# A change to a kernel

A Trainium2 kernel in Tile. Each change is traced through the code before it is run; then its result is given, and at the end why.

## The inputs

From the reference program:

~~~python
kernel_name = 'mk_flamingo_gated_d4_seqx_r8_aca9c9'
~~~

The reference program's inputs, by name, type and shape:

~~~text
x: float32 [16, 128, 128]
ctx_768: float32 [16, 77, 96]
g_xattn: float32 [4]
g_ffn: float32 [4]
L0_xattn_wq: float32 [128, 128]
L0_xattn_bq: float32 [128]
L0_xattn_wk: float32 [96, 128]
L0_xattn_bk: float32 [128]
L0_xattn_wv: float32 [96, 128]
L0_xattn_bv: float32 [128]
L0_xattn_wo: float32 [128, 128]
L0_xattn_bo: float32 [128]
L0_ffn_uzman_embeddings: float32 [8, 128]
L0_ffn_W1: float32 [8, 128, 512]
L0_ffn_b1: float32 [8, 512]
L0_ffn_W2: float32 [8, 512, 128]
L0_ffn_b2: float32 [8, 128]
L0_ffn_onbellek_durumu: float32 [8]
L1_xattn_Wq: float32 [128, 1024]
L1_xattn_Wk: float32 [96, 1024]
L1_xattn_Wv: float32 [96, 1024]
L1_xattn_Wo: float32 [1024, 128]
L1_xattn_bo: float32 [128]
L1_ffn_gate_w: float32 [128, 8]
L1_ffn_gate_b: float32 [8]
L1_ffn_expert_w: float32 [8, 128, 128]
L1_ffn_expert_b: float32 [8, 128]
L2_xattn_Wq: float32 [128, 128]
L2_xattn_bq: float32 [128]
L2_xattn_Wk: float32 [96, 128]
L2_xattn_bk: float32 [128]
L2_xattn_Wv: float32 [96, 128]
L2_xattn_bv: float32 [128]
L2_ffn_rms_w: float32 [128]
L2_ffn_gate_w: float32 [8, 128]
L2_ffn_W1: float32 [8, 128, 512]
L2_ffn_b1: float32 [8, 512]
L2_ffn_W2: float32 [8, 512, 128]
L2_ffn_b2: float32 [8, 128]
L3_xattn_Wq: float32 [128, 128]
L3_xattn_bq: float32 [128]
L3_xattn_Wk: float32 [96, 128]
L3_xattn_bk: float32 [128]
L3_xattn_Wv: float32 [96, 128]
L3_xattn_bv: float32 [128]
L3_xattn_Wo: float32 [128, 128]
L3_xattn_bo: float32 [128]
L3_ffn_W_fc: float32 [512, 128]
L3_ffn_ln_w: float32 [512]
L3_ffn_ln_b: float32 [512]
L3_ffn_W_proj: float32 [128, 512]
~~~

## The kernel

This version passes the check below. Parts that the changes do not touch are left out, as marked.

~~~python
from bisect import insort
from contextlib import ExitStack
import numpy as np
import concourse.bass as bass
import concourse.tile as tile
from concourse import mybir
from concourse._compat import with_exitstack
from concourse.ap import dram_disjoint_views
from concourse.masks import make_identity, make_upper_triangular
F32 = mybir.dt.float32
I32 = mybir.dt.int32
AF = mybir.ActivationFunctionType
# ... lines 13 to 15 left out
P = 128
B, S, D = 16, 128, 128
SK, DC = 77, 96
KP = 112
GB = 4
NG = B // GB
GT = GB * S
# ... lines 23 to 29 stand in the diff
TMAX = 2 * NT - 1
WX = 2 * HID + NC + D
LN_EPS = 1e-5
RMS_EPS = 1e-6
_WIDTHS = [
# ... lines 35 to 37 left out
    ("full", NT - 1), ("first", NE), ("later", NE), ("nth", TMAX),
# ... lines 39 to 44 left out
def _split(side):
    out, inside = [], None
    for w in side.replace("(", " ( ").replace(")", " ) ").split():
# ... lines 48 to 52 left out
        elif inside is not None:
            inside.append(w)
        else:
            out.append([w])
    return out
class Tile_:
    def __init__(self, tag, shape, dtype, name, nth):
        self.tag, self.shape, self.dtype, self.name, self.nth = tag, tuple(shape), dtype, name, nth
        self.free = int(np.prod(shape[1:]))
        self.users, self.seen, self.real, self.slot = [], [], None, None
class View:
    def __init__(self, base, calls, at, p0, fixed=None):
        self.base, self.calls, self.at, self.p0, self.fixed = base, calls, at, p0, fixed
    @property
    def shape(self):
        return self.at.shape
    def __getitem__(self, key):
        key = key if isinstance(key, tuple) else (key,)
        p0 = self.p0
        if isinstance(key[0], slice):
            p0 += key[0].indices(self.at.shape[0])[0]
        return View(self.base, [*self.calls, ("get", key)], self.at[key], p0)
    def rearrange(self, pattern, **sizes):
        left, right = (_split(s) for s in pattern.split("->"))
        known = dict(sizes)
        for names, n in zip(left, self.at.shape):
            free = [a for a in names if a not in known]
            rest = n // int(np.prod([known[a] for a in names if a in known]))
            for a in free:
                known[a] = rest
        names = [a for g in left for a in g]
        at = self.at.reshape([known[a] for a in names])
        at = at.transpose([names.index(a) for g in right for a in g])
        at = at.reshape([int(np.prod([known[a] for a in g])) for g in right])
        fixed = self.region() if self.base.tag == "dram" else None
        return View(self.base, [*self.calls, ("turn", pattern, sizes)], at, self.p0, fixed)
    def to_broadcast(self, shape):
        return View(self.base, [*self.calls, ("wide", shape)], np.broadcast_to(self.at, shape), self.p0)
    def region(self):
        if self.fixed is not None:
            return self.fixed
        got = np.zeros(self.base.free, np.uint8)
        got[self.at[0].ravel()] = 1
        return self.p0, self.p0 + self.at.shape[0], int.from_bytes(np.packbits(got).tobytes(), "big")
    def made(self):
        v = self.base.real
        for c in self.calls:
            if c[0] == "get":
                v = v[c[1]]
            elif c[0] == "turn":
                v = v.rearrange(c[1], **c[2])
            else:
                v = v.to_broadcast(c[1])
        return v
def _real(v):
    return v.made() if isinstance(v, View) else v
# ... lines 109 to 111 left out
class Op:
    def __init__(self, n, engines, us, after, order, size):
        self.n, self.engines, self.us, self.after, self.order = n, engines, us, after, order
# ... lines 115 to 120 stand in the diff
        self.nth, self.work, self.full = 0, 0.0, True
    def run(self, t, us, dense):
        while us > 1e-9:
            k = int(t / self.LONG)
            while self.nth < k:
                share = self.work / self.LONG
                self.full = share >= (self.FEW if self.full else self.MANY)
                self.nth, self.work = self.nth + 1, 0.0
            speed = 1.0 if self.full else 0.5
            part = min(us, max((k + 1) * self.LONG - t, 1e-6) * speed)
            us -= part
            t += part / speed
            self.work += part / speed * dense
        return t
class Program:
# ... lines 136 to 141 stand in the diff
        for e in ("tensor", "vector", "scalar", "gpsimd", "sync"):
            setattr(self, e, _Engine(self, e))
        self.either = _Engine(self, "vector", "scalar")
        self.spare = _Engine(self, "vector", "gpsimd")
    def tile(self, shape, dtype, tag, name=None, real=None):
        nth = self.count.get(tag, 0)
        self.count[tag] = nth + 1
        self.slots.setdefault(tag, 2 if tag[:2] in ("g_", "r_") and tag[-1] == "8" else 1)
        t = Tile_(tag, shape, dtype, name, nth)
        t.real = real
# ... lines 152 to 158 stand in the diff
            op.engines = engines
        else:
            op = Op(len(self.ops), engines, us, landing, len(self.ops) + self.shift, size)
# ... lines 162 to 168 stand in the diff
                t = v.base
                p0, p1, mask = v.region()
                kept = []
                for other, q0, q1, m, w, g in t.seen:
                    hit = p0 < q1 and q0 < p1 and mask & m
                    if hit and (w or is_write) and other is not op and (g is None or g != group):
                        op.deps.add(other.n)
                    if not (is_write and group is None and p0 <= q0 and q1 <= p1 and m & ~mask == 0):
                        kept.append((other, q0, q1, m, w, g))
                kept.append((op, p0, p1, mask, is_write, group))
                t.seen = kept
                if t.real is None and t not in op.tiles:
                    op.tiles.append(t)
                    t.users.append(op)
        return op
    class _Joined:
        def __init__(self, prog, us):
            self.prog, self.us = prog, us
        def __enter__(self):
            p = self.prog
            op = Op(len(p.ops), None, [0.0], 0.0, len(p.ops) + p.shift, 0)
            p.ops.append(op)
            p.joined = op
        def __exit__(self, *_):
            if self.us is not None:
                self.prog.joined.us = [self.us]
                self.prog.joined.dense = min(1.0, self.prog.joined.streamed / self.us)
            self.prog.joined = None
    def together(self, us=None):
        return self._Joined(self, us)
    def forward(self, order, ahead, bias, busy):
        ops = self.ops
        weigh = dict.fromkeys(("tensor", "scalar", "gpsimd", "sync"), 0.0)
        weigh["vector"] = busy
# ... lines 203 to 209 stand in the diff
            op.left = len(op.deps)
            for t in op.tiles:
                if t.users[0] is op:
                    t.slot, t.left = None, len(t.users)
        for n in order:
            for t in ops[n].tiles:
                if t.slot is None:
                    t.slot, t.nth = -1, len(unplaced.setdefault(t.tag, []))
                    unplaced[t.tag].append(t.nth)
        ready = set()
        def get_ready(op):
            op.when = []
            for e in op.engines:
                ends = [
                    x.end + (self.LAG[x.engine] if x.engine != e or x.after else 0.0)
                    for x in (ops[d] for d in op.deps)
                ]
                op.when.append(max(ends, default=0.0))
# ... lines 228 to 231 left out
        def place(op, keep):
            at, got, mine = 0.0, [], {}
            for t in op.tiles:
# ... lines 235 to 239 left out
                if len(frees) - len(k) <= (self.reserve.get(t.tag, 1) if older and keep else 0):
                    return None
                when, i = frees[len(k)]
                k.append(t.nth)
                at = max(at, when)
                got.append((t, i))
            return at, got
        while len(out) < len(ops):
            best = None
            for keep in (True, False):
                for n in ready:
                    op = ops[n]
# ... lines 252 to 257 stand in the diff
                            t += self.LOAD
                        cost = us * weigh[e] + bias * (op.pos - oldest)
                        if best is not None and (t + cost if keep else op.pos) > best[0][0]:
                            continue
                        if got is None:
                            got = place(op, keep)
                        if got is None:
                            break
                        if op.pos > oldest + ahead and got[1] and keep:
                            if not any(x.left == 1 and x.slot >= 0 for x in op.tiles):
                                break
                        t = max(t, got[0])
                        key = (t + cost, op.pos) if keep else (op.pos, t)
                        if best is None or key < best[0]:
                            best = (key, op, e, t, got[1], us)
                if best is not None:
                    break
            if best is None:
                return None
            _, op, e, t, got, us = best
            op.engine, op.start = e, t
            op.end = clock.run(t, us, op.dense) if e == "tensor" else t + us
            free[e] = op.end
            if e in op.port:
# ... lines 282 to 287 stand in the diff
            for tl, i in got:
                tl.slot = i
                spaces[tl.tag].remove(next(x for x in spaces[tl.tag] if x[1] == i))
                unplaced[tl.tag].remove(tl.nth)
            ready.discard(op.n)
            out.append(op.n)
            for m in self.back[op.n]:
                ops[m].left -= 1
                if not ops[m].left:
                    get_ready(ops[m])
            for tl in op.tiles:
                tl.left -= 1
                if not tl.left:
                    when = max(u.end + self.LAG[u.engine] for u in tl.users)
                    insort(spaces[tl.tag], (when, tl.slot))
            while oldest < len(ops) and ops[order[oldest]].end is not None:
                oldest += 1
        return max(op.end for op in ops)
    def backward(self):
        ops = self.ops
        free = dict.fromkeys(("tensor", "vector", "scalar", "gpsimd", "sync"), 0.0)
        left = [len(b) for b in self.back]
# ... lines 310 to 312 left out
        for _ in ops:
            n = min(ready, key=lambda n: (max(when[n], free[ops[n].engine]), -ops[n].end, -n))
            op = ops[n]
            us = op.us[op.engines.index(op.engine)]
# ... lines 317 to 326 left out
        return sorted(range(len(ops)), key=lambda n: (-ends[n], n))
# ... lines 328 to 334 left out
        for _ in range(rounds):
# ... lines 336 to 344 left out
        for op, (op.start, op.end, op.engine) in zip(ops, times):
# ... lines 346 to 348 left out
        return sorted(ops, key=lambda op: (op.start, op.n))
    def emit(self, pools):
        order = self.arrange()
        with self.tc.manual_schedule():
            for op in order:
                for t in (t for t in op.tiles if t.real is None):
                    t.real = pools(t.tag).tile(
                        list(t.shape), t.dtype, tag=f"{t.tag}_{t.slot}", name=t.name
                    )
                engine = getattr(self.nc, op.engine)
# ... lines 359 to 361 left out
def n_of(v):
    return int(np.prod(v.shape[1:]))
class _Engine:
    def __init__(self, prog, *names):
        self.prog, self.names = prog, names
    def __getattr__(self, what):
        def recorded(*args, group=None, covers=None, **kw):
            every = [*args, *kw.values()]
            outs = [kw["out"]] if "out" in kw else [args[0]]
            if kw.get("accum_out") is not None:
                outs.append(kw["accum_out"])
            offsets = [v.ap for v in every if isinstance(v, Rows)]
            views = [v for v in every if isinstance(v, View)] + [v for v in offsets]
            writes = [v for v in outs if isinstance(v, View)]
            reads = [v for v in views if not any(v is w for w in writes)]
            def call(engine):
                f = what
                if f == "copy_any":
                    f = "copy" if engine is self.prog.nc.scalar else "tensor_copy"
                done = {
                    k: bass.IndirectOffsetOnAxis(ap=_real(v.ap), axis=0) if isinstance(v, Rows) else _real(v)
                    for k, v in kw.items()
                }
                getattr(engine, f)(*(_real(a) for a in args), **done)
            if covers is not None:
# ... lines 387 to 396 stand in the diff
                if e == "gpsimd" and "dma" not in what
                or e == "vector" and two and all(v.base.tag not in ("sc", "bank") for v in views)
# ... lines 399 to 405 stand in the diff
        if "dma" in what:
            src = kw.get("in_", args[1] if len(args) > 1 else None)
# ... lines 408 to 414 stand in the diff
            return 2 * max(0.112, 0.00084 * n_of(kw["rhs"])), 0.0, 0
        n = max([n_of(v) for v in (out, *args[1:]) if hasattr(v, "shape")])
        if engine == "gpsimd":
            if ALU.pow in args:
                return 0.8 + 0.06 * n, 0.0, 0
            return (0.12 + n / 1200 if what == "memset" else 0.25 + n / 620), 0.0, 0
        if engine == "scalar":
# ... lines 422 to 427 stand in the diff
    ctx: ExitStack, tc: tile.TileContext, x, ctxa, ctx4, cols, rows, b2s, emb, wqo0, wkv0, wx0,
    wq1, wk1, wv1, wo1, we1, wq2, wkv2, wx2, wqo3, wkv3, wf3, out,
):
    whole = ctx.enter_context(tc.tile_pool(name="whole", bufs=1))
    psum = ctx.enter_context(tc.tile_pool(name="psum", bufs=1, space=PSUM))
    slots = {
        "sc": 2, "bank": 4, "large": 11, "middle": 15, "kk": 6, "at": 4, "v3": 9, "mv": 3,
# ... lines 435 to 437 left out
    reserve = {"sc": 1, "bank": 2, "large": 4, "middle": 5, "v3": 3, "kk": 2, "at": 2}
    nc = Program(tc.nc, tc, slots, reserve)
    class Tiles:
        def tile(self, shape, dtype=F32, tag=None, name=None):
            return nc.tile(shape, dtype, tag, name)
    sb = Tiles()
    def sc_tile(name):
        return sb.tile([P, 2, 512], F32, tag="sc", name=name)
    def tp_tile(name):
        return sb.tile([P, 4, P], F32, tag="bank", name=name)
    def mm_tile(name):
        return sb.tile([P, 512], F32, tag="bank", name=name)
    def evac(o, i):
        nc.either.copy_any(o, i)
    def load(name, src, tag=None):
        t = sb.tile(list(src.shape), F32, tag=tag or name, name=name)
        nc.sync.dma_start(t, src)
        return t
# ... lines 456 to 459 left out
    ctx_sb = load("ctx_sb", ctxa)
# ... lines 461 to 465 left out
        at, w = COLS[name]
        return cs[:, at + i : at + (w if n is None else i + n)]
    ident_ = whole.tile([P, P], F32, tag="ident", name="ident")
    make_identity(tc.nc, ident_)
    ident = nc.tile([P, P], F32, "ident", "ident", real=ident_)
# ... lines 471 to 486 left out
    own = sb.tile([P, 3, 4, 8], F32, tag="own", name="own")
# ... lines 488 to 506 left out
    def normalised(o, i, mv, rstd, off, b):
        m, r, k = mv[:, b, 0:1], rstd[:, b : b + 1], off[:, b : b + 1]
        def call(engine):
# ... lines 510 to 516 left out
        us = [0.21 + n / 960, 0.27 + n / 1210]
# ... lines 518 to 521 left out
        xn = sb.tile([P, GB, D], F32, tag="middle", name=f"xn_{name}")
# ... lines 523 to 525 left out
    def transposed(xn, name, scale=None):
        tp = tp_tile(f"xnT_ps_{name}")
# ... lines 528 to 530 left out
        xnT = sb.tile([P, GT], F32, tag="middle", name=f"xnT_{name}")
# ... lines 532 to 537 left out
    def ctx_of(g, b=None, k=DC + 1):
        if b is None:
            return ctx_sb[:k, g * GK : (g + 1) * GK]
        return ctx_sb[:k, (g * GB + b) * SK : (g * GB + b + 1) * SK]
# ... lines 542 to 544 left out
        q = sb.tile([P, GT], F32, tag="middle", name=f"q_{name}")
# ... lines 546 to 554 left out
        v = sb.tile([SK, GB * heads, dh + 1], F32, tag="middle", name=f"v_{name}")
# ... lines 556 to 558 left out
    def probabilities(scores, n, scale, name):
        shape = list(scores.shape)
        mx = sb.tile([P, 8], F32, tag="mx", name=f"mx_{name}")[:, :n]
        at = sb.tile([P, 8, SK], F32, tag="at", name=f"at_{name}")[:, :n, :]
# ... lines 563 to 567 left out
        else:
            wide = mx_v[:, :, None].to_broadcast(shape)
        nc.vector.tensor_reduce(mx_v, scores, AX.X, ALU.max)
        nc.vector.tensor_tensor(at_v, scores, wide, ALU.subtract)
        nc.scalar.activation(at, at, AF.Exp, scale=scale)
        return at
    def keys_first(at, slots, name):
        tp = tp_tile(f"aT_ps_{name}")
        with nc.together():
            for i, s in enumerate(slots):
                nc.tensor.transpose(tp[:SK, i, :], at[:, s, :], ident)
        aT = sb.tile([SK, 4, P], F32, tag="middle", name=f"aT_{name}")
        evac(aT, tp[:SK])
        return aT
    def add_row(g, row):
        wide = bos[:, None, row * D : (row + 1) * D].to_broadcast([P, GB, D])
        nc.gpsimd.tensor_tensor(xs[g], xs[g], wide, ALU.add)
    def add_to(xv, y, t):
        nc.vector.scalar_tensor_tensor(xv, y, t, xv, ALU.mult, ALU.add)
    def narrow_values(g, wv, n):
# ... lines 588 to 607 stand in the diff
    def narrow_heads(layer, wqo, wkv, bq, row, t, groups):
        for g in groups:
            n = f"a{layer}_{g}"
            mm = mm_tile(f"k_ps_{n}")
            nc.tensor.matmul(mm[:, :GK], lhsT=wkv[: DC + 1, :D], rhs=ctx_of(g), start=True, stop=True)
            kr = sb.tile([P, GB, SK], F32, tag="middle", name=f"kr_{n}")
            evac(kr, mm[:, :GK].rearrange("p (b j) -> p b j", b=GB))
            kk = sb.tile([P, GB, 4, SK], F32, tag="kk", name=f"kk_{n}")
            shape = [P, GB, 4, SK]
            nc.gpsimd.tensor_tensor(
                kk,
                kr[:, :, None, :].to_broadcast(shape),
                col("hmask")[:, None, :, None].to_broadcast(shape),
                ALU.mult,
            )
            vbs = narrow_values(g, wkv[: DC + 1, D : 2 * D], n)
# ... lines 624 to 626 left out
            oT = sb.tile([P, GB, S], F32, tag="middle", name=f"oT_{n}")
            for b in range(GB):
                scs = [sc_tile(f"sc_{n}_{b}_{hf}") for hf in range(2)]
                for hf in range(2):
                    with nc.together(0.72):
                        for i in range(2):
                            r = 32 * (2 * hf + i)
                            nc.tensor.matmul(
                                scs[hf][:, i, :PK],
                                lhsT=q[r : r + 32, b * S : (b + 1) * S],
# ... lines 637 to 639 left out
                            )
                ats, chunks = [], []
                for hf in range(2):
# ... lines 643 to 672 stand in the diff
                                    lhsT=w[: a.shape[0]], rhs=a, start=(c == 0), stop=(c == 2),
                                )
                rs = sb.tile([P, S], F32, tag="rs", name=f"rs_{n}_{b}")
                nc.vector.reciprocal(rs, av[:, P : 2 * P])
                nc.vector.tensor_tensor(oT[:, b, :], av[:, :P], rs, ALU.mult)
            y = mm_tile(f"y_{n}")
            with nc.together():
                for b in range(GB):
                    nc.tensor.matmul(
                        y[:, b * D : (b + 1) * D], lhsT=oT[:, b, :], rhs=wqo[:, D : 2 * D],
# ... lines 683 to 695 stand in the diff
                    for par in range(2):
# ... lines 697 to 710 stand in the diff
            for i in range(4):
                kk = sb.tile([P, GB, 4, SK], F32, tag="kk", name=f"kk_{n}_{i}")
                for j in range(2):
                    sc = sc_tile(f"k_ps_{n}_{i}_{j}")
                    for k in range(2):
                        h = 4 * i + 2 * j + k
                        nc.tensor.matmul(
                            sc[:, k, :GK], lhsT=heads1_sb[:, h * P : (h + 1) * P],
                            rhs=ctx_of(g, k=DC), start=True, stop=True,
                        )
                    evac(
                        kk[:, :, 2 * j : 2 * j + 2, :].rearrange("p b h j -> p h b j"),
                        sc[:, :, :GK].rearrange("p h (b j) -> p h b j", b=GB),
                    )
                kks.append(kk)
# ... lines 726 to 740 stand in the diff
                    with nc.together():
                        for i in range(2):
                            nc.tensor.matmul(
                                sc[:, i, : 4 * SK], lhsT=xnT[:, b * S : (b + 1) * S],
                                rhs=kks[2 * hf + i][:, b].rearrange("p h j -> p (h j)"),
                                start=True, stop=True,
                            )
                    scores = sc[:, :, : 4 * SK].rearrange("p a (h j) -> p a h j", h=4)
                    at = probabilities(scores, 8, 64.0**-0.5, m)
                    rs = sb.tile([P, 8], F32, tag="rs1", name=f"rs_{m}")
                    nc.vector.tensor_reduce(rs, at, AX.X, ALU.add)
                    nc.vector.reciprocal(rs, rs)
# ... lines 753 to 778 stand in the diff
        for g in groups:
            n = f"a2_{g}"
            mm = mm_tile(f"k_ps_{n}")
            nc.tensor.matmul(mm[:, :GK], lhsT=wkv[: DC + 1, :D], rhs=ctx_of(g), start=True, stop=True)
            kk = sb.tile([P, GK], F32, tag="kk", name=f"kk_{n}")
            evac(kk, mm[:, :GK])
            v = v_proj(g, wkv[:, D : 2 * D], 1, n)
            xnT = transposed(layernorm(g, n), n)
            q = q_proj(xnT, wq, bq, n)
            sc = sc_tile(f"sc_{n}")[:, 0, :GK].rearrange("p (b j) -> p b j", b=GB)
            for b in range(GB):
                nc.tensor.matmul(
                    sc[:, b, :], lhsT=q[:, b * S : (b + 1) * S], rhs=kk[:, b * SK : (b + 1) * SK],
                    start=True, stop=True,
                )
            at = probabilities(sc, GB, 1.0, n)
            aT = keys_first(at, range(GB), n)
# ... lines 796 to 812 left out
        def make(self, shape, tag, name=""):
# ... lines 814 to 849 left out
    def route0(R, d, t):
# ... lines 851 to 857 left out
        sc = R.small("g_sc")
# ... lines 859 to 931 left out
    def add_expert_biases(g, w, b2, n):
        tp = tp_tile(f"wT_ps_{n}")
# ... lines 934 to 945 left out
        shape = [(NE + TMAX) * P, D]
        return nc.tile(shape, F32, "dram", name, real=tc.dram_tile(shape, F32, name=name))
# ... lines 948 to 978 left out
    def send(d, t):
# ... lines 980 to 985 left out
        at = mm_tile(f"place_ps_{n}")[:, : (NT + 1) * NE].rearrange("p (i e) -> p i e", e=NE)
# ... lines 987 to 1009 left out
        base = R.make([P, NE], "r_base")
# ... lines 1011 to 1018 left out
        nc.vector.tensor_tensor(row, row, col("first")[:, None, :].to_broadcast(R.e3), ALU.add)
        nc.vector.tensor_tensor(row, row, sel, ALU.mult)
        d.idx = sb.tile([P, 2, NT], I32, tag=f"r_idx{d.hf}", name=f"idx_{n}")
        last = R.per_token("r_last")
# ... lines 1023 to 1051 left out
        else:
            part = R.small("r_part")
# ... lines 1054 to 1058 left out
    def sorted_experts(ds, wx, act):
        layer = ds[0].layer
        scale = col("rms_w") if layer == 2 else None
        first = [[(d, e) for e in range(NE)] for d in ds]
        later = [[(d, NE + j) for j in range(d.more)] for d in ds]
        runs = [later[0][:NE], later[0][NE:], first[0], first[1], later[1][:NE], later[1][NE:]]
# ... lines 1065 to 1067 left out
        for i, (d, j) in enumerate(tiles_):
            if j < NE and d is ds[1]:
                of_tile.append(of_tile[i - NE])
            else:
                of_tile.append(len(order))
                order.append((d, j))
        columns = {}
        def load_columns(k):
            d, j = order[k]
            wt = sb.tile([P, WX], F32, tag="large", name=f"wx_{layer}_{k}")
            if j < NE:
                nc.sync.dma_start(wt, wx[j])
            else:
                at = d.owner[0:1, j - NE : j - NE + 1]
# ... lines 1082 to 1088 stand in the diff
            d, j = runs[c][0]
            k = len(runs[c])
            t = sb.tile([P, NE, D], F32, tag="large", name=f"rows_{layer}_{c}")
            nc.sync.dma_start(
                t[:, :k, :], d.rows[j * P : (j + k) * P].rearrange("(k p) d -> p k d", p=P)
            )
            rows_in.append(t)
            rows_T.append(sb.tile([P, NE, P], F32, tag="large", name=f"rowsT_{layer}_{c}"))
        quads = [(c, k) for c, r in enumerate(runs) for k in range(0, len(r), GB)]
        where = [
            (q, c, u) for q, (c, k) in enumerate(quads) for u in range(k, min(k + GB, len(runs[c])))
        ]
        def turn_rows(q):
# ... lines 1102 to 1105 left out
            tp = tp_tile(f"rT_ps_{layer}_{q}")
# ... lines 1107 to 1114 left out
        for i, (d, j) in enumerate(tiles_):
# ... lines 1116 to 1120 left out
            wt = columns[of_tile[i]]
            sc = mm_tile(f"h_ps_{layer}_{i}")
            h = sb.tile([P, HID], F32, tag="middle", name=f"h_{layer}_{i}")
# ... lines 1124 to 1157 left out
    def linear_experts(g, xnT, w, n):
        we = we1_sb.rearrange("p e f -> p (e f)")
        for i in range(GB):
            sc = sc_tile(f"y_{n}_{i}")
# ... lines 1162 to 1166 left out
            part = sb.tile([P, 4, D], F32, tag="middle", name=f"part_{n}_{i}")
# ... lines 1168 to 1175 left out
    def ternary():
# ... lines 1177 to 1190 left out
        for i in range(2):
            wv = wf3_sb[:, i * HID : (i + 1) * HID]
            neg = sb.tile([P, 2, GT], F32, tag="large", name=f"t_neg_{i}")[:, 0, :]
# ... lines 1194 to 1197 left out
    def ternary_ffn(g, t):
# ... lines 1199 to 1201 left out
        for i in range(2):
            sc = sc_tile(f"h_ps_{n}_{i}")
# ... lines 1204 to 1209 left out
            h = sb.tile([P, 2, HID], F32, tag="large", name=f"h_{n}_{i}")
# ... lines 1211 to 1214 left out
        for b in range(GB):
            h = hs[b]
            normalised(h, h, *stats, b)
            tp = tp_tile(f"hT_ps_{n}_{b}")
# ... lines 1219 to 1221 left out
            hT = sb.tile([P, NC, S], F32, tag="middle", name=f"hT_{n}_{b}")
# ... lines 1223 to 1242 left out
    def load_router():
# ... lines 1244 to 1257 left out
        nc.tensor.transpose(rp[:, NE : 2 * NE], emb_u, ident[:NE, :NE])
# ... lines 1259 to 1262 left out
    def room(tag):
        return psum if tag in ("sc", "bank") else whole
    zero = sb.tile([P, D], F32, tag="junk", name="zero")
    nc.gpsimd.memset(zero, 0.0)
    for t in sorted_x:
        k = t.shape[0] // P
        nc.gpsimd.dma_start(
            t.rearrange("(k p) d -> p k d", p=P), zero[:, None, :].to_broadcast([P, k, D])
        )
    a0 = (0, wqo0_sb, wkv0_sb, col("bq0"), 0, gate(0))
    narrow_heads(*a0, [0])
    route = load_router()
    b2_sb = load("b2_sb", b2s)
# ... lines 1276 to 1282 stand in the diff
        settle(d, 0)
        settle(d, 1)
        send(d, t)
    narrow_heads(*a0, [1])
# ... lines 1287 to 1298 stand in the diff
        w = route1(Route(n, GB), [xnT], gate(5))
        add_expert_biases(g, w, b2_sb, n)
        linear_experts(g, xnT, w, n)
    for g in range(NG):
        wide_heads(gate(1), [g])
        linear_ffn(g)
        one_head(wq2_sb, wkv2_sb, col("bq2"), gate(2), [g])
        if g % 2:
# ... lines 1307 to 1313 stand in the diff
        narrow_heads(3, wqo3_sb, wkv3_sb, col("bq3"), 2, gate(3), [g])
        ternary_ffn(g, gate(7))
    nc.emit(room)
def _wide(v):
    return np.broadcast_to(v[None, :], (P, v.shape[0]))
def _experts(w1, b1, w2, b2):
    w2 = w2.reshape(NE, NC, P, D).transpose(0, 2, 1, 3).reshape(NE, P, HID)
    b1 = b1.reshape(NE, NC, P).transpose(0, 2, 1)
    return np.concatenate([w1, w2, b1, np.broadcast_to(b2[:, None, :], (NE, P, D))], axis=2)
def _arrays(i):
    def under(w, b):
        return np.concatenate([w, b[None, :]], axis=0)
    def padded(a):
        return np.concatenate([a, np.zeros((KP - DC - 1, a.shape[1]), np.float32)], axis=0)
    def kv(p, k="Wk", v="Wv"):
        return padded(
            np.concatenate([under(i[p + k], i[p + "bk"]), under(i[p + v], i[p + "bv"])], axis=1)
        )
# ... lines 1332 to 1338 stand in the diff
        "bq0": i["L0_xattn_bq"][:, None],
        "bq2": i["L2_xattn_bq"][:, None],
        "bq3": i["L3_xattn_bq"][:, None],
        "rms_w": i["L2_ffn_rms_w"][:, None],
        "ln_w": i["L3_ffn_ln_w"].reshape(NC, P).T,
        "ln_b": i["L3_ffn_ln_b"].reshape(NC, P).T,
        "gate1": i["L1_ffn_gate_w"],
        "gate2": i["L2_ffn_gate_w"].T,
        "gate1_b": _wide(i["L1_ffn_gate_b"]),
        "cache": _wide(i["L0_ffn_onbellek_durumu"]),
        "hmask": heads.astype(np.float32),
        "tri": _wide(tri.astype(np.float32).reshape(-1)),
        "full": _wide(np.arange(1, NT, dtype=np.float32) * P),
        "first": _wide(np.arange(NE, dtype=np.float32) * P),
        "later": _wide((NE - 1 - np.arange(NE, dtype=np.float32)) * P),
        "nth": _wide(np.arange(TMAX, dtype=np.float32)),
        "pmask": (pair // SK == np.arange(4)).astype(np.float32).reshape(P, 12),
    }
    ctxT = i["ctx_768"].reshape(B * SK, DC).T
    ctxa = np.concatenate([ctxT, np.ones((1, B * SK), np.float32)], axis=0)
    ctx4 = np.broadcast_to(ctxa.reshape(DC + 1, B, 1, SK), (DC + 1, B, 4, SK)).reshape(DC + 1, -1)
# ... lines 1360 to 1366 stand in the diff
        "emb": i["L0_ffn_uzman_embeddings"],
        "wqo0": np.concatenate([i["L0_xattn_wq"], i["L0_xattn_wo"]], axis=1),
        "wkv0": kv("L0_xattn_", "wk", "wv"),
# ... lines 1370 to 1376 stand in the diff
        "wkv2": kv("L2_xattn_"),
        "wx2": _experts(*(i[f"L2_ffn_{k}"] for k in ("W1", "b1", "W2", "b2"))),
        "wqo3": np.concatenate([i["L3_xattn_Wq"], i["L3_xattn_Wo"]], axis=1),
        "wkv3": kv("L3_xattn_"),
        "wf3": np.concatenate(
            [
                i["L3_ffn_W_fc"].T,
                i["L3_ffn_W_proj"].T.reshape(NC, P, D).transpose(1, 0, 2).reshape(P, NC * D),
            ],
            axis=1,
        ),
    }
def kernel(**inputs):
# ... lines 1390 to 1392 left out
    arrays, args = {}, []
    for name, a in _arrays({k: np.asarray(v) for k, v in inputs.items()}).items():
# ... lines 1395 to 1403 left out
~~~

## The check

Each version is built for the chip and then run in the instruction-level simulator with its race detector on. The run must end, and the outputs must be finite and agree with the reference within bounds. A version can fail by a data race, a semaphore race, a deadlock, NaN or inf, wrong values, a read of memory that it has not written, or a refusal by the build. The simulator fills memory that was never written with NaN and refuses most reads of bytes that still belong to an earlier tile. Tile gives a tile its slot at its first write; tiles of one tag take their slots in the order in which the code first writes them, while other ready work may be reordered; a deadlock over slots is found when the kernel is built. The race detector takes semaphore waits and drains, with what follows from them, as order. Queue order serves between TensorE's matmuls and transposes, except in the row-tile case below; on another engine it does not order a compute instruction's write after an earlier compute instruction's read, whatever the distance. It also counts as data races, when nothing orders them, two engines on one PSUM bank and 32-partition quadrant, reads included; two matmuls from different row tiles of one tiling mode into one bank and quadrant; and two Pool instructions in which different Q7 cores both read or both write the same 16 partitions, the cores being counted from each operand's start partition. A wait on an engine's compute instruction covers its earlier compute instructions. Most reads of SBUF or PSUM bytes last written under another tensor's name are refused, padding included.

## Change 1, to the kernel above

~~~diff
--- before.py
+++ after.py
@@ -23,7 +23,7 @@
 GK = GB * SK
 NH = 16
 PK = 4 * SK
-CHUNKS = ((0, P), (P, P), (2 * P, PK - 2 * P))
+CH = 103
 NE, HID = 8, 512
 NC = HID // P
 NT = 2 * GB
@@ -115,6 +115,7 @@
         self.size, self.calls, self.deps, self.tiles = size, [], set(), []
         self.start = self.end = self.engine = None
         self.dense, self.streamed, self.port, self.table = 1.0, 0.0, (), None
+        self.mode, self.first_mode = None, None
 class _Clock:
     LONG, FEW, MANY = 3.413, 0.40, 0.78
     def __init__(self):
@@ -136,6 +137,7 @@
     LAG = {"tensor": 0.25, "vector": 0.08, "scalar": 0.08, "gpsimd": 0.1, "sync": 0.1}
     RATE = 290e3
     LOAD = 1.28
+    TURN = 0.092
     def __init__(self, nc, tc, slots, reserve):
         self.nc, self.tc, self.slots, self.reserve = nc, tc, slots, reserve
         self.ops, self.count, self.joined, self.shift = [], {}, None, 0
@@ -152,7 +154,7 @@
         at = np.broadcast_to(np.arange(t.free).reshape(1, *shape[1:]), shape)
         return View(t, [], at, 0)
     def record(self, engines, call, reads, writes, us, landing=0.0, group=None, size=0, streamed=0.0,
-               port=(), table=None):
+               port=(), table=None, mode=None):
         if self.joined is not None:
             op = self.joined
             op.us = us if op.engines is None else [a + b for a, b in zip(op.us, us)]
@@ -162,7 +164,9 @@
             self.ops.append(op)
         op.calls.append(call)
         op.streamed += streamed
-        op.port, op.table = port, table
+        op.port, op.table, op.mode = port, table, mode
+        if op.first_mode is None:
+            op.first_mode = mode
         op.dense = min(1.0, op.streamed / max(op.us[0], 1e-3))
         for views, is_write in ((reads, False), (writes, True)):
             for v in views:
@@ -203,7 +207,7 @@
         free = dict.fromkeys(("tensor", "vector", "scalar", "gpsimd", "sync"), 0.0)
         spaces = {tag: [(0.0, i) for i in range(n)] for tag, n in self.slots.items()}
         unplaced, out, wire, oldest = {}, [], 0.0, 0
-        clock, port, table = _Clock(), 0.0, 0
+        clock, port, table, mode = _Clock(), 0.0, 0, None
         for k, n in enumerate(order):
             op = ops[n]
             op.pos, op.end = k, None
@@ -252,6 +256,8 @@
                     got = None
                     for e, when, us in zip(op.engines, op.when, op.us):
                         t = max(free[e], when)
+                        if e == "tensor" and op.first_mode != mode:
+                            t = max(t, free[e] + self.TURN)
                         if e in op.port:
                             t = max(t, port)
                         if op.table not in (None, table):
@@ -282,6 +288,8 @@
                 port = op.end
             if op.table is not None:
                 table = op.table
+            if e == "tensor":
+                mode = op.mode
             if op.after:
                 wire = max(wire, op.end) + op.size / self.RATE
                 op.end = wire + op.after
@@ -387,10 +395,12 @@
                 writes.append(covers)
             costs = [self.cost(e, what, args, kw, outs[0]) for e in self.names]
             us = [c[0] for c in costs]
-            streamed = 0.0
+            streamed, mode = 0.0, None
             if self.names[0] == "tensor":
                 moved, passes = (args[2], 1) if what == "transpose" else (kw["rhs"], 2)
                 streamed = passes * n_of(moved) / 1200 * moved.shape[0] / 128
+                fixed = args[1] if what == "transpose" else kw["lhsT"]
+                mode = tuple(n if n <= 64 else P for n in (fixed.shape[0], n_of(fixed)))
             two = what[:6] in ("tensor", "scalar") and what not in ("tensor_reduce",)
             port = tuple(
                 e for e in self.names
@@ -399,7 +409,7 @@
             )
             table = TABLES.get(args[2]) if what == "activation" else None
             return self.prog.record(
-                self.names, call, reads, writes, us, costs[0][1], group, costs[0][2], streamed, port, table
+                self.names, call, reads, writes, us, costs[0][1], group, costs[0][2], streamed, port, table, mode
             )
         return recorded
     def cost(self, engine, what, args, kw, out):
@@ -408,7 +418,7 @@
             size = 4 * min(int(np.prod(v.shape)) for v in (out, src))
             if what == "indirect_dma_start":
                 return 1.27, 2.6, 65536
-            return (1.0 if engine == "gpsimd" else 0.08), 1.9, size
+            return (1.0 if engine == "gpsimd" else 0.08), 1.9 + min(1.4, size / 4e5), size
         if engine == "tensor":
             if what == "transpose":
                 return 0.109, 0.0, 0
@@ -422,6 +432,8 @@
             extra = 0.1 if isinstance(kw.get("bias"), View) else 0.0
             extra += 0.2 if kw.get("accum_out") is not None else 0.0
             return 0.17 + n / 1210 + extra, 0.0, 0
+        if what == "reciprocal":
+            return 0.13 + n / 155, 0.0, 0
         return 0.17 + n / 960 + (0.05 if what == "scalar_tensor_tensor" else 0.0), 0.0, 0
 @with_exitstack
 def tile_gated_blocks(
@@ -588,20 +600,20 @@
         got = []
         for b in range(GB):
             at = (g * GB + b) * PK
-            cx = sb.tile([KP, 3 * P], F32, tag="v3", name=f"cx_{n}_{b}")
-            nc.sync.dma_start(cx, ctx4[:, at : at + 3 * P])
+            cx = sb.tile([KP, 3 * CH], F32, tag="v3", name=f"cx_{n}_{b}")
+            nc.sync.dma_start(cx, ctx4[:, at : at + 3 * CH])
             vp = mm_tile(f"v_ps_{n}_{b}")[:, : 3 * D]
             with nc.together():
                 for c in range(3):
                     nc.tensor.matmul(
-                        vp[:, c * D : (c + 1) * D],
-                        lhsT=cx[: DC + 1, c * P : (c + 1) * P], rhs=wv,
+                        vp[:CH, c * D : (c + 1) * D],
+                        lhsT=cx[: DC + 1, c * CH : (c + 1) * CH], rhs=wv,
                         start=True, stop=True,
                     )
-            vr = sb.tile([P, 3, 4, 32], F32, tag="v3", name=f"vr_{n}_{b}")
-            evac(vr, vp.rearrange("p (c k d) -> p c k d", c=3, k=4))
-            vb = sb.tile([P, 3, 4, 32], F32, tag="v3", name=f"vb_{n}_{b}")
-            mask = own.rearrange("p c h d -> p c (h d)")[:, :, None, :].to_broadcast([P, 3, 4, 32])
+            vr = sb.tile([CH, 3, 4, 32], F32, tag="v3", name=f"vr_{n}_{b}")
+            evac(vr, vp[:CH].rearrange("p (c k d) -> p c k d", c=3, k=4))
+            vb = sb.tile([CH, 3, 4, 32], F32, tag="v3", name=f"vb_{n}_{b}")
+            mask = own[:CH].rearrange("p c h d -> p c (h d)")[:, :, None, :].to_broadcast([CH, 3, 4, 32])
             nc.gpsimd.tensor_tensor(vb, vr, mask, ALU.mult)
             got.append(vb)
         return got
@@ -643,30 +655,23 @@
                     scores = scs[hf][:, :, :PK].rearrange("p a (h j) -> p a h j", h=4)
                     at = probabilities(scores, 8, 8.0**-0.5, f"{n}_{b}_{hf}")
                     ats.append(at.rearrange("p r j -> p (r j)"))
-                for hf in range(2):
-                    tp = tp_tile(f"aT_ps_{n}_{b}_{hf}")
+                for c in range(3):
+                    m = min(CH, PK - c * CH)
+                    tp = tp_tile(f"aT_ps_{n}_{b}_{c}")
                     with nc.together():
-                        for i in range(4):
-                            at = PK * (i // 2) + P * (i % 2)
-                            nc.tensor.transpose(tp[:, i, :], ats[hf][:, at : at + P], ident)
-                    aT = sb.tile([P, 4, P], F32, tag="middle", name=f"aT_{n}_{b}_{hf}")
-                    evac(aT, tp)
-                    chunks += [[aT[:, 0, :], aT[:, 1, :]], [aT[:, 2, :], aT[:, 3, :]]]
-                last = CHUNKS[2][1]
-                tp = tp_tile(f"aTr_ps_{n}_{b}")
-                with nc.together():
-                    for k in range(4):
-                        at = PK * (k % 2) + 2 * P
-                        nc.tensor.transpose(tp[:last, k, :], ats[k // 2][:, at : at + last], ident)
-                aT = sb.tile([last, 4, P], F32, tag="middle", name=f"aTr_{n}_{b}")
-                evac(aT, tp[:last])
+                        for k in range(4):
+                            at = PK * (k % 2) + c * CH
+                            nc.tensor.transpose(tp[:m, k, :], ats[k // 2][:, at : at + m], ident)
+                    aT = sb.tile([m, 4, P], F32, tag="middle", name=f"aT_{n}_{b}_{c}")
+                    evac(aT, tp[:m])
+                    chunks.append(aT)
                 av = mm_tile(f"av_{n}_{b}")
                 ones_of = own.rearrange("p c h d -> p c (h d)")
-                with nc.together(1.4):
+                with nc.together(1.6):
                     for sums in range(2):
                         for c in range(3):
                             for k in range(4):
-                                a = (chunks[k] + [aT[:, k, :]])[c]
+                                a = chunks[c][:, k, :]
                                 w = ones_of[:, c, :] if sums else vbs[b][:, c, k, :]
                                 nc.tensor.matmul(
                                     av[32 * k : 32 * k + 32, sums * P : (sums + 1) * P],
@@ -683,13 +688,14 @@
                         start=True, stop=True,
                     )
             add_to(xs[g].rearrange("p b d -> p (b d)"), y, t)
-    def wide_weights():
-        wq = sb.tile([P, 8 * P], F32, tag="large", name="wq_1")
-        nc.sync.dma_start(wq, wq1)
-        wk = sb.tile([P, 8 * DC], F32, tag="large", name="wk_1")
-        nc.sync.dma_start(wk, wk1)
+    def fused(name, tag, left, right):
+        lt = sb.tile([P, 8 * DC], F32, tag="large", name=f"{name}_l")
+        nc.sync.dma_start(lt, left)
+        rt = sb.tile([P, 8 * P], F32, tag="large", name=f"{name}_r")
+        nc.sync.dma_start(rt.rearrange("p (c d) -> p c d", d=P), right)
+        got = sb.tile([DC, NH * P], F32, tag=tag, name=name)
         for i in range(2):
-            sc = sc_tile(f"wqk_ps_{i}")
+            sc = sc_tile(f"{name}_ps_{i}")
             for c in range(4):
                 at = 4 * i + c
                 with nc.together(0.3):
@@ -697,14 +703,38 @@
                         rows = slice(64 * par, 64 * par + 64)
                         nc.tensor.matmul(
                             sc[:DC, par, c * P : (c + 1) * P],
-                            lhsT=wk[rows, at * DC : (at + 1) * DC],
-                            rhs=wq[rows, at * P : (at + 1) * P], start=True, stop=True,
+                            lhsT=lt[rows, at * DC : (at + 1) * DC],
+                            rhs=rt[rows, at * P : (at + 1) * P], start=True, stop=True,
                         )
-            half_of = heads1_sb[:, 8 * i * P : 8 * (i + 1) * P]
+            half_of = got[:, 8 * i * P : 8 * (i + 1) * P]
             half_of = half_of.rearrange("p (c k d) -> p c k d", k=2, d=P)
             for par in range(2):
                 evac(half_of[:, :, par, :], sc[:DC, par].rearrange("p (c d) -> p c d", d=P))
+        return got
+    shape_u = [B, NH, SK, D]
+    all_u = nc.tile(shape_u, F32, "dram", "all_u", real=tc.dram_tile(shape_u, F32, name="all_u"))
+    def send_values(wvo, c):
+        first, n = c * P, min(P, B * SK - c * P)
+        for i in range(2):
+            sc = sc_tile(f"u_ps_{c}_{i}")
+            for j in range(2):
+                nc.tensor.matmul(
+                    sc[:n, j, :], lhsT=ctx_sb[:DC, first : first + n],
+                    rhs=wvo[:, (2 * i + j) * 512 : (2 * i + j + 1) * 512], start=True, stop=True,
+                )
+            u = sb.tile([P, 8, D], F32, tag="large", name=f"u_{c}_{i}")
+            evac(u[:n], sc[:n].rearrange("p a (h d) -> p (a h) d", d=D))
+            at = first
+            while at < first + n:
+                b, k = divmod(at, SK)
+                m = min(SK - k, first + n - at)
+                nc.sync.dma_start(
+                    all_u[b, 8 * i : 8 * i + 8, k : k + m, :].rearrange("h k d -> k h d"),
+                    u[at - first : at - first + m],
+                )
+                at += m
     def wide_heads(t, groups):
+        rest = 8 * SK - 4 * P
         for g in groups:
             n = f"a1_{g}"
             kks = []
@@ -726,15 +756,17 @@
             xnT = transposed(layernorm(g, n), n)
             add_row(g, 1)
             for b in range(GB):
-                v = sb.tile([SK, NH, 64], F32, tag="large", name=f"v_{n}_{b}")
-                sc = sc_tile(f"v_ps_{n}_{b}")
-                for j in range(2):
-                    nc.tensor.matmul(
-                        sc[:SK, j, :], lhsT=ctx_of(g, b, DC), rhs=wv1_sb[:, j * 512 : (j + 1) * 512],
-                        start=True, stop=True,
+                rows = all_u[g * GB + b].rearrange("h k d -> (h k) d")
+                us, ats = [], []
+                for hf in range(2):
+                    m = f"{n}_{b}_{hf}"
+                    u = sb.tile([P, 5, D], F32, tag="large", name=f"u_{m}")
+                    at = hf * 8 * SK
+                    nc.sync.dma_start(
+                        u[:, :4, :], rows[at : at + 4 * P].rearrange("(c p) d -> p c d", p=P)
                     )
-                evac(v, sc[:SK].rearrange("p a (h d) -> p (a h) d", d=64))
-                oTs = []
+                    nc.sync.dma_start(u[:rest, 4, :], rows[at + 4 * P : at + 8 * SK])
+                    us.append(u)
                 for hf in range(2):
                     m = f"{n}_{b}_{hf}"
                     sc = sc_tile(f"sc_{m}")
@@ -753,26 +785,28 @@
                     nc.gpsimd.tensor_tensor(
                         at, at, rs[:, :, None].to_broadcast([P, 8, SK]), ALU.mult
                     )
-                    tp = tp_tile(f"oT_ps_{m}")
-                    for i in range(2):
-                        aT = keys_first(at, range(4 * i, 4 * i + 4), f"{m}_{i}")
-                        with nc.together(0.55):
-                            for j in range(4):
-                                par = j % 2
-                                nc.tensor.matmul(
-                                    tp[64 * par : 64 * par + 64, 2 * i + j // 2, :],
-                                    lhsT=v[:, 8 * hf + 4 * i + j, :], rhs=aT[:, j, :],
-                                    start=True, stop=True,
-                                )
-                    oT = sb.tile([P, 4, S], F32, tag="middle", name=f"oT_{m}")
-                    evac(oT, tp)
-                    oTs.append(oT)
+                    ats.append(at.rearrange("p r j -> p (r j)"))
+                pieces = []
+                for hf in range(2):
+                    tp = tp_tile(f"aT_ps_{n}_{b}_{hf}")
+                    with nc.together():
+                        for c in range(4):
+                            nc.tensor.transpose(tp[:, c, :], ats[hf][:, c * P : (c + 1) * P], ident)
+                    aT = sb.tile([P, 4, P], F32, tag="middle", name=f"aT_{n}_{b}_{hf}")
+                    evac(aT, tp)
+                    pieces += [(aT[:, c, :], us[hf][:, c, :]) for c in range(4)]
+                tp = tp_tile(f"aTr_ps_{n}_{b}")
+                with nc.together():
+                    for hf in range(2):
+                        nc.tensor.transpose(tp[:rest, hf, :], ats[hf][:, 4 * P :], ident)
+                aT = sb.tile([P, 2, P], F32, tag="middle", name=f"aTr_{n}_{b}")
+                evac(aT[:rest], tp[:rest, :2, :])
+                pieces += [(aT[:rest, hf, :], us[hf][:rest, 4, :]) for hf in range(2)]
                 y = mm_tile(f"y_{n}_{b}")[:, :D]
                 with nc.together():
-                    for c in range(8):
+                    for c, (a, u) in enumerate(pieces):
                         nc.tensor.matmul(
-                            y, lhsT=oTs[c // 4][:, c % 4, :], rhs=wo1_sb[:, c, :],
-                            start=(c == 0), stop=(c == 7),
+                            y, lhsT=a, rhs=u, start=(c == 0), stop=(c == len(pieces) - 1)
                         )
                 add_to(xs[g][:, b, :], y, t)
     def one_head(wq, wkv, bq, t, groups):
@@ -1082,7 +1116,7 @@
                 def call(engine):
                     e = engine.value_load(at.made(), min_val=0, max_val=NE - 1)
                     engine.dma_start(wt.made(), wx[bass.ds(e, 1)].rearrange("o p f -> (o p) f"))
-                nc.record(("sync",), call, [at], [wt], [0.3], 2.1, None, 4 * P * WX)
+                nc.record(("sync",), call, [at], [wt], [0.3], 3.4, None, 4 * P * WX)
             columns[k] = wt
         rows_in, rows_T = [], []
         def load_rows(c):
@@ -1276,7 +1310,6 @@
     we1_sb = load("we1_sb", we1.rearrange("e d f -> d e f"))
     wq2_sb = load("wq2_sb", wq2)
     wkv2_sb = load("wkv2_sb", wkv2)
-    wv1_sb = load("wv1_sb", wv1)
     f0 = [Dispatch(0, i, 2) for i in range(2)]
     f2 = [Dispatch(2, i, 1) for i in range(2)]
     def route_half(d, t):
@@ -1287,12 +1320,11 @@
     route_half(f0[0], gate(4))
     narrow_heads(*a0, [2, 3])
     route_half(f0[1], gate(4))
+    heads1_sb = fused("heads1_sb", "heads1", wk1, wq1.rearrange("p (c d) -> p c d", d=P))
+    heads2_sb = fused("heads2_sb", "heads2", wv1, wo1.rearrange("(c p) d -> p c d", p=P))
+    for c in range(-(-B * SK // P)):
+        send_values(heads2_sb, c)
     sorted_experts(f0, wx0, AF.Gelu)
-    wide_w = sb.tile([P, NH * P + 8 * D], F32, tag="wide_w", name="wide_w")
-    heads1_sb = wide_w[:DC, : NH * P]
-    wo1_sb = wide_w[:, NH * P : NH * P + 8 * D].rearrange("p (c d) -> p c d", d=D)
-    nc.sync.dma_start(wo1_sb, wo1.rearrange("(c p) d -> p c d", p=P))
-    wide_weights()
     def linear_ffn(g):
         n = f"f1_{g}"
         xnT = transposed(layernorm(g, n), n)
@@ -1307,7 +1339,7 @@
             route_half(f2[g // 2], gate(6))
     wqo3_sb = load("wqo3_sb", wqo3, tag="wqo0_sb")
     wkv3_sb = load("wkv3_sb", wkv3, tag="wkv0_sb")
-    wf3_sb = load("wf3_sb", wf3, tag="wv1_sb")
+    wf3_sb = load("wf3_sb", wf3, tag="heads2")
     ternary()
     sorted_experts(f2, wx2, AF.Silu)
     for g in range(NG):
@@ -1332,7 +1364,7 @@
     def by_head(w):
         return w.T.reshape(NH // 2, P, w.shape[0]).transpose(1, 0, 2).reshape(P, -1)
     heads = (np.arange(P)[:, None] % 32) // 8 == np.arange(4)[None, :]
-    pair = np.arange(3 * P).reshape(3, P).T[:, :, None]
+    pair = np.arange(P)[:, None, None] + CH * np.arange(3)[None, :, None]
     tri = np.arange(NE)[None, :] < np.arange(NE)[:, None]
     parts = {
         "g": np.concatenate([_wide(i["g_xattn"]), _wide(i["g_ffn"])], axis=1),
@@ -1360,7 +1392,7 @@
     return {
         "x": i["x"],
         "ctxa": padded(ctxa),
-        "ctx4": padded(np.concatenate([ctx4, ctx4[:, : 3 * P - PK]], axis=1)),
+        "ctx4": padded(np.concatenate([ctx4, ctx4[:, : 3 * CH - PK]], axis=1)),
         "cols": np.concatenate([parts[n] for n, _ in _WIDTHS], axis=1),
         "rows": _wide(np.concatenate([i["L0_xattn_bo"], i["L1_xattn_bo"], i["L3_xattn_bo"]])),
         "b2s": i["L1_ffn_expert_b"],
@@ -1370,7 +1402,7 @@
         "wx0": _experts(*(i[f"L0_ffn_{k}"] for k in ("W1", "b1", "W2", "b2"))),
         "wq1": by_head(i["L1_xattn_Wq"]),
         "wk1": by_head(i["L1_xattn_Wk"]),
-        "wv1": i["L1_xattn_Wv"],
+        "wv1": by_head(i["L1_xattn_Wv"]),
         "wo1": i["L1_xattn_Wo"],
         "we1": i["L1_ffn_expert_w"],
         "wq2": i["L2_xattn_Wq"],
~~~

### Trace

1. Hunks in order.
- `CHUNKS` is replaced by `CH = 103`.
- `mode`, `first_mode`, `TURN`, new DMA and reciprocal costs, `together(1.6)` and 3.4 alter only the planner's timing.
- `narrow_values`: `cx` is [112, 309], `vp[:CH]`, `vr` and `vb` are [103,3,4,32] (tags v3, bank).
- `narrow_heads`: three transposed chunks of 103, 103 and 102 rows (bank, middle).
- `wide_weights` becomes `fused`, with new tags heads1 and heads2 [96, 2048]; new DRAM tile `all_u` [16,16,77,128]; new `send_values` (sc, large).
- `wide_heads` loads `u` [128,5,128] from `all_u`, transposes flat probabilities, and sums ten matmuls into `y`.
- `wv1_sb` and `wide_w` go; `wf3_sb` takes tag heads2.
- Host side: `pair`, the `ctx4` padding, and `wv1` by head.

2. Narrow values. PK = 308 and 3·CH = 309. Is the last load in range? `at` = 15·308 = 4620 ends at 4929, and `ctx4` has 4928 + (309−308) = 4929 columns. Row 308 is the next batch's first context column, so it is finite. `pair` gives p + 103c. For c=2, p=102 it is 308, 308//77 = 4 matches no head, and the mask is 0. `pmask` still reshapes to [128,12]. The three matmuls write columns 0–383 of one bank, 103 partitions each, and `evac` reads `vp[:CH]` only.

3. Narrow chunks. `m` is 103, 103, 102. For k=3, c=2, `at` = 308+206 = 514 and ends at 616, the width of `ats`. `aT` is [m,4,128], and `w[: a.shape[0]]` cuts `vb` and `own` to m rows, so both operands agree and row 308 is never used. `start=(c == 0)` runs for k = 0..3 into different quadrants of `av`. The Trainium skill, "PSUM — Partial Sum Buffer", says groups in different quadrants of one bank are independent. The sums=1 starts clear bits after the sums=0 groups are complete, and data survives a clear. All these matmuls have 102 or 103 rows from partition 0, one row tile. Three middle tiles are live per b, as before.

4. `fused` for heads2. `by_head(Wv)` is [128, 8·96], which matches `lt`. Row p of chunk c is head 2c + p//64. `wo1.rearrange("(c p) d -> p c d")` puts the same head's rows of Wo in `rt`. The product is Wv_h·Wo_h, [96,128]. The two row tiles `par` 0 and 1 write `sc[:DC, par]`, different banks, and each bank sees one row tile within this tile. `half_of[:, :, par, :]` places it at head 8i+2c+par, so all 2048 columns of `got` are written. Tags heads1 and heads2 get one slot through `setdefault`.

5. `send_values`. B·SK = 1232 gives c = 0..9, and the last has n = 80. `rhs` for (i,j) holds heads 8i+4j to 8i+4j+3 in 512 columns, one bank each, so `(a h)` is head 8i+0..7.
- c=0: (b=0, k=0, m=77), then (b=1, k=0, m=51) from `u[77:128]`.
- c=1: first=128, (1,51,26), (2,0,77), (3,0,25).
- c=9: first=1152, (14,74,3), (15,0,77), ending at 1232.

Every key of every batch and head is stored once, and only `u[:n]` is read. The SBUF side takes partitions from dim 0, and the DRAM runs are 512 B.

6. Does each load of `all_u` follow its stores in the planner? For DRAM, `region()` marks `self.at[0].ravel()` with partition range `p0` to `p0 + shape[0]`.
- Store: `all_u[b, 8i:8i+8, k:k+m, :]` has an integer first key, so p0 = 0 and `at` is [8,m,128]. `rearrange` fixes the region at (0, 8, mask of head 8i, keys k..k+m).
- Load: `all_u[gb].rearrange` fixes (0, 16, head 0). Then `rows[at : at + 4 * P]` goes through `__getitem__`, which builds a View without `fixed`. For hf=0 the second `rearrange` computes (0, 512, mask of row 0), which is head 0, key 0. It hits only i=0 stores with k=0, for any b, since b is not in the mask.
- The other three loads have p0 = 512, 616 and 1128, which never overlap 0..8. They get no dependency on any store.

So the planner's graph misses most store→load edges. Stores with i=1 and equal k also overwrite one another's `seen` entries.

7. What is the consequence? `emit` issues ops sorted by planned start through the real Tile calls, with `all_u` a `tc.dram_tile`. Tile derives waits from that issue order. A load issued after its store is seen as a read after write. A load issued before its store reads unwritten DRAM. The question is therefore whether a load can be planned before a store it needs.

8. Placement of an unordered load. It has no deps, so it is ready at time 0. It first-writes or shares a "large" tile `u`. With keep=True, a first write beyond `oldest + ahead` is refused unless a tile has `left == 1`, which a fresh `u` does not.
- hf=0: the first load places the tile and waits on all k=0, i=0 stores, including (15,0,77) of c=9, the last chunk. The second load, `u[:rest, 4, :]`, writes other columns and has no dependency on the first, so it can place the tile itself. It then meets the `ahead` test as well.
- All of `sorted_experts(f0, …)` lies in program order between the stores and the first `wide_heads`. In the first order the loads enter the window only once `oldest` is near them, so after the stores.
- The keep=False pass picks the smallest `op.pos`.
- Later rounds take `order` from `backward()`, which places loads late, just before their consumers, and those consumers follow the layer-0 experts. With edges missing, however, the i=1 stores have no successors, and `backward` may rank them at the very end of the order. In that order a load would have a lower pos than its store.
- Forward still schedules ready ops at the earliest time. But the first matmul into each `u_ps_{c}_{i}` places an sc tile and is held back by the same `ahead` test when its pos is late.

The lines that set `ahead`, seed `backward` and choose among rounds (310–346) are left out, as is the `__getitem__` bookkeeping in `record` lines 152–168 beyond the diff. The printed key `-ops[n].end` takes late-ending ops first among equal times. Successor-less stores are ready at once in the backward pass, so they get small `ends` and sort last under `(-ends[n], n)`. Such a round frees the early critical path, which favours its selection.

9. Wide heads arithmetic. `rest` = 616−512 = 104. Rows of `u` are (h k) flat and match the columns of `ats`. `u[:rest, 4]` and `aT[:rest]` are read only where written. Ten matmuls form one group, started at c=0, all from partition 0. The at tag holds 2 of 4 slots and large 2 of 11.

10. Space. Per partition, heads1 and heads2 add 16 KiB, and `wide_w` (12 KiB) and tag wv1_sb (at least 4 KiB) go. `wf3_sb` reuses heads2 after the last `send_values` matmul, through the slot's release time.

11. Weighing. Indices, banks and shapes close in steps 2–5, 9 and 10. The one defect is that of step 6: the i=1 stores and the k>0 stores have no planned edge to their loads. Step 8 shows the backward ordering pushes exactly those stores last, so a load of `all_u` can be issued first and read unwritten DRAM. This is possible rather than certain, since the round selection is left out and a first-order plan keeps stores early. The forecast is a read of unwritten memory, with a pass as the next most likely outcome.

Verdict before the run: it reads memory that it has not written, or goes out of bounds (chance of passing: 42 in 100).

### Result

The version produced NaN or inf.

~~~text
NonfiniteError: all_u_73 has 65536 nan elements, 100%
~~~

## Trying a fix

Steps 6 and 8 found this fault. The message names `all_u`, and its 65536 elements are 512 rows of 128, the size of the load into `u[:, :4, :]`. At 100% NaN it is likely an `hf=1` load, which has no planned edge to any store.

~~~diff
--- before.py
+++ after.py
@@ -72,5 +72,5 @@
         if isinstance(key[0], slice):
             p0 += key[0].indices(self.at.shape[0])[0]
-        return View(self.base, [*self.calls, ("get", key)], self.at[key], p0)
+        return View(self.base, [*self.calls, ("get", key)], self.at[key], p0, self.fixed)
     def rearrange(self, pattern, **sizes):
         left, right = (_split(s) for s in pattern.split("->"))
@@ -712,5 +712,5 @@
                 evac(half_of[:, :, par, :], sc[:DC, par].rearrange("p (c d) -> p c d", d=P))
         return got
-    shape_u = [B, NH, SK, D]
+    shape_u = [B * NH * SK, D]
     all_u = nc.tile(shape_u, F32, "dram", "all_u", real=tc.dram_tile(shape_u, F32, name="all_u"))
     def send_values(wvo, c):
@@ -730,5 +730,7 @@
                 m = min(SK - k, first + n - at)
                 nc.sync.dma_start(
-                    all_u[b, 8 * i : 8 * i + 8, k : k + m, :].rearrange("h k d -> k h d"),
+                    all_u[(b * NH + 8 * i) * SK : (b * NH + 8 * i + 8) * SK].rearrange(
+                        "(h k) d -> k h d", k=SK
+                    )[k : k + m],
                     u[at - first : at - first + m],
                 )
@@ -757,5 +759,5 @@
             add_row(g, 1)
             for b in range(GB):
-                rows = all_u[g * GB + b].rearrange("h k d -> (h k) d")
+                rows = all_u[(g * GB + b) * NH * SK : (g * GB + b + 1) * NH * SK]
                 us, ats = [], []
                 for hf in range(2):
~~~

With flat rows, each load's region is exact, and each store claims the 616 rows of its batch and head half. Two stores of one such block are chained, so the load follows both. The addresses stay the same. The risks are that the added edges change the planned order and expose a slot deadlock or a race, and that a left-out use of a sliced DRAM view reacts to the kept region. Both look smaller than the gain. Chance of passing: 80 in 100.

The patched version passed the check.

The passing run confirms the missing planner edges and cures the fault: each store and load now claims real rows. It does not show which load failed, and the patched version was not run on a chip. The kept `self.fixed` makes two key ranges of one 616-row block overlap, so the planner chains those stores without need. `__getitem__` still leaves `p0` unmoved for an integer first key, a place to mend.

## Why change 1 failed

The rule comes from the code: `record` adds an edge only where the ranges and masks from `region()` overlap, and `emit` issues ops by planned start.

The kernel before the change has the same `__getitem__` and passes. Its printed load `d.rows[j * P : (j + k) * P].rearrange(...)` slices first and rearranges last, so `p0` counts real rows.

A chip would be harmed too (not run): the code issues the load first, so it would fetch stale HBM bytes.

The trace in hindsight. Step 6 decided it. The result settles step 11's doubt, since a load was issued first.

Step 8 is false twice. "The i=1 stores have no successors": each has a write-after-write edge to a later i=1 store with overlapping keys, and only the last, (15,0,77), has none. The `__getitem__` bookkeeping called "left out" is printed, as are those `record` lines.

Step 8's account of `backward` and round selection rested on left-out lines and remains a guess, as did step 2's link from `pmask` to `own`. Step 11 missed that the chain orders the k>0, i=0 stores before the large hf=0 load, so its claim that the backward ordering pushes "exactly those stores last" does not hold for them. No second fault showed once the patched version ran.

To carry over. When a kernel with its own dependency tracker gains a DRAM scratch tile, compute by hand the region the tracker records for each store view and each load view, including slices taken after a `rearrange`, and confirm that every load is ordered after each of its stores, by an overlap of its own or through a chain of edges.
